# A change to a kernel

A Trainium2 kernel in raw Bass. Each change is traced through the code before it is run; then its result is given, and at the end why.

## The inputs

From the reference program:

~~~python
kernel_name = 'mk_vit_tower_d1_tok_img1024_r4_7b8331'
~~~

The reference program's inputs, by name, type and shape:

~~~text
x: float32 [8, 512, 256, 4]
L0_tok_weight: float32 [256, 4]
L0_tok_weighted_sum: float32 [256, 256]
L0_attn_qkv_w: float32 [768, 256]
L0_attn_qkv_b: float32 [768]
L0_attn_out_w: float32 [256, 256]
L0_attn_out_b: float32 [256]
L0_ffn_Wg: float32 [256, 8]
L0_ffn_bg: float32 [8]
L0_ffn_W1: float32 [8, 256, 1024]
L0_ffn_b1: float32 [8, 1024]
L0_ffn_W2: float32 [8, 1024, 256]
L0_ffn_b2: float32 [8, 256]
~~~

## The kernel

This version passes the check below. Parts that the changes do not touch are left out, as marked.

~~~python
from contextlib import ExitStack
import concourse.bass as bass
from concourse import mybir
F32 = mybir.dt.float32
F32R = mybir.dt.float32r
F16 = mybir.dt.float16
I32 = mybir.dt.int32
ALU = mybir.AluOpType
ACT = mybir.ActivationFunctionType
AX = mybir.AxisListType
P = 128
BATCHES = 8
TOKENS = 512
TT = TOKENS // P
D = 256
DK = D // P
TAPS = 4
XK = D * TAPS // P
HEADS = 16
HD = D // HEADS
GROUPS = HEADS // 4
QKV = 3 * D
EXPERTS = 8
HIDDEN = 1024
HM = HIDDEN // P
CHUNKS = EXPERTS * HM
LAG = 3
HBUFS = 4
UNITS = GROUPS * TT
LN_EPS = 1e-5
NORM_EPS = 1e-12
SCORE_SCALE = HD ** -0.5
ONE_BITS = 127 << 23
EXPONENT = 0x7F800000
RSQRT_GUESS = 0x5F3759DF
TOP = 2.0 ** 14
FLOOR = 2.0 ** -40
def attention_order(alone=False):
    steps = []
    for t in range(TT):
        steps += [(MIX[t - 1] - 0.05 if t else 0.3, "split", t), (MIX[t], "mix", t),
                  (9.0 + 1.5 * t, "ln1_turn", t), (10.55 + 1.5 * t, "qkv", t), (10.6 + 1.5 * t, "rotate", t),
                  (UNIT[max(t - 1, 0)] + 0.1 * min(t, 1), "unit", t), (UNIT[t] + 0.3, "stack", t)]
    steps += [(6.8, "ln1", 0), (15.7, "qk_norm", 0), (24.0, "out_bias", 0)]
    if alone:
        early = ["mix_weights 0", "split_half 0", "mix_weights 1", "split_half 1", "split 1", "split 2", "mix 0",
                 "split 3", "mix 1", "projections 0", "ln1_half 0", "mix 2", "mix 3", "ln1_turn 0", "ln1_turn 1",
                 "ln1_half 1", "qkv 0", "rotate 0", "ln1_turn 2", "qkv 1", "rotate 1", "ln1_turn 3", "qkv 2",
                 "rotate 2", "qkv 3", "rotate 3", "qk_norm 0", "unit 0", "unit 1", "stack 0", "unit 2", "stack 1",
                 "unit 3", "stack 2", "stack 3", "projections 1"]
        steps = [(0.1 * k, name.split()[0], int(name.split()[1])) for k, name in enumerate(early)]
        steps.append((30.0, "out_bias", 0))
    first = 25.6
    for n in range(2 * UNITS):
        steps.append((first + PACE * n, "scores", n))
    for u in range(UNITS):
        steps.append((first + PACE * min(2 * u + 3, 2 * UNITS) + 1e-6, "weigh", u))
    for g in range(GROUPS):
        steps += [(first + PACE * (8 * (g + 1) + 1) + 0.15, "out_copy", g),
                  (first + PACE * (8 * (g + 1) + 3) + 0.2, "out_turn", g)]
    tail = first + PACE * (2 * UNITS + 4) + 1
    for t in range(TT):
        steps += [(tail + t, "att_turn", t), (tail + t + 1.1, "project", t), (tail + 7.6 + 0.8 * t, "ln2_turn", t),
                  (tail + 8.5 + 0.8 * t, "logits", t)]
    steps += [(tail + 5.2, "ln2", 0), (tail + 11.2, "gates", 0), (tail + 12.7, "gates_turn", 0),
              (tail + 13.7, "bias2", 0)]
    steps.sort(key=lambda s: s[0])
    return steps
PACE = 0.66
MIX = [2.1, 3.5, 4.9, 6.3]
UNIT = [18.55, 19.4, 20.2, 21.0]
PIECES = 4
def bodies():
    attention = attention_order()
    prep = []
    for e in range(2, EXPERTS):
        start = HM * (e - 1)
        early = (-7.7, -4.0, 2.3, 3.1, 3.9, 4.7)
        late = (0.2, 1.2, 3.6, 4.3, 5.0, 5.8, 6.6)
        stages = [("maxima", 2 * e), ("maxima", 2 * e + 1)][e == 2:] + [("scales", e)]
        stages += [("parts", PIECES * e + p) for p in range(PIECES)]
        prep += [(start + at, *stage) for at, stage in zip(early if e == 2 else late, stages)]
    def merge(waiting, done=0):
        waiting, order = sorted(waiting, key=lambda s: s[0]), []
        for c in range(CHUNKS + LAG):
            if c < CHUNKS:
                if c >= done:
                    order.append(("f1", c))
                while waiting and waiting[0][0] < c + 0.5:
                    order.append(waiting.pop(0)[1:])
            else:
                while waiting:
                    order.append(waiting.pop(0)[1:])
            if c >= LAG:
                order.append(("f2", c - LAG))
                if (c - LAG) % HM == HM - 1:
                    order.append(("acc", (c - LAG) // HM))
            while waiting and waiting[0][0] < c + 1:
                order.append(waiting.pop(0)[1:])
        return order
    between = {("scores", 0): [("maxima", 0), ("maxima", 1), ("reduce", 0), ("scales", 0),
                               ("parts", 0), ("parts", 1), ("parts", 2), ("parts", 3)],
               ("scores", 12): [("maxima", 2), ("maxima", 3), ("reduce", 1), ("scales", 1), ("parts", 4), ("parts", 5)],
               ("scores", 20): [("parts", 6), ("parts", 7)], ("scores", 28): [("maxima", 4)],
               ("logits", TT - 1): [("f1", 0)],
               ("gates", 0): [("f1", 1)]}
    first = []
    for step in attention_order(alone=True):
        first += [step[1:]] + between.get(step[1:], [])
    return first, merge(attention + prep, done=2), merge(attention), merge([])
def exps_first(order):
    order = list(order)
    for k in range(len(order) - 1):
        if order[k][0] == "f1" and order[k + 1][0] == "scores":
            order[k], order[k + 1] = order[k + 1], order[k]
    return order
class Signal:
    def __init__(self, sem, per_batch):
        self.sem, self.per_batch = sem, per_batch
    def at(self, batch, count):
        return batch * self.per_batch + count
def wait(eng, signal, batch, count):
    value = signal.at(batch, count)
    if not (isinstance(value, int) and value <= 0):
        eng.wait_ge(signal.sem, value)
class Chain:
    def __init__(self, sem):
        self.sem, self.count = sem, 0
    def link(self, eng, ins):
        ins.then_inc(self.sem, 1)
        self.count += 1
        eng.wait_ge(self.sem, self.count)
def build(nc, x_t, mix_w, mix_sum_t, qkv_w_t, qkv_b, out_w_t, out_b, gate_w, gate_b, w1, b1_t, w2, b2,
          rope_cos, rope_sin, unit, out):
    first_order, second_order, merged, last_order = bodies()
    w1_parts = nc.dram_tensor("w1_parts", [EXPERTS, P, 2, DK, HIDDEN], F16, kind="Internal").ap()
    maxima_rows = nc.dram_tensor("maxima_rows", [EXPERTS - 2, P, 3], F32, kind="Internal").ap()
    w2_parts = nc.dram_tensor("w2_parts", [EXPERTS, P, 2, HM, D], F16, kind="Internal").ap()
    with ExitStack() as ctx:
        def sb(name, shape, dt=F32):
            return ctx.enter_context(nc.sbuf_tensor(name, shape, dt))
        def bank(name):
            return ctx.enter_context(nc.psum_tensor(name, [P, 512], F32))
        def two_banks(name):
            return ctx.enter_context(nc.psum_tensor(name, [P, 2, 512], F32))
        def sem(name):
            return ctx.enter_context(nc.semaphore(name))
        def signal(name, per_batch):
            return Signal(sem(name), per_batch)
        ident = sb("ident", [P, P])
        mix = sb("mix", [P, 2, XK, D], F32R)
        qkvw = sb("qkvw", [P, 2, DK, QKV], F32R)
        outw = sb("outw", [P, 2, DK, D], F32R)
        qkvb = sb("qkvb", [P, QKV])
# ... lines 155 to 173 left out
        qk = sb("qk", [P, TT, 2 * D])
        tmp_a = sb("tmp_a", [P, 2 * D])
        tmp_b = sb("tmp_b", [P, 2 * D])
        stack = sb("stack", [P, 2, HEADS, 4, HD], F16)
        qt = sb("qt", [P, HEADS // 2, TOKENS], F16)
        kt = sb("kt", [P, HEADS // 2, TOKENS], F16)
        v1 = sb("v1", [P, TT, HEADS, 2, HD])
        probs = [sb(f"probs{i}", [P, 4, TOKENS]) for i in range(2)]
        xh = sb("xh", [P, XK, P], F32R)
        xl = sb("xl", [P, XK, P], F32R)
        spare_w1 = w1s[1][:].rearrange("p a k n -> p (a k n)").bitcast(F32).rearrange("p (i k t) -> p i k t", i=2, t=P)
        odd_x = [[outw[:, i].rearrange("p k n -> p (k n)").rearrange("p (k t) -> p k t", t=P) for i in range(2)],
# ... lines 186 to 219 left out
        pow2 = sb("pow2", [P, 2])
        inv2 = sb("inv2", [P, 2])
        scl = sb("scl", [P, 2])
        both_s = two_banks("bank_s")
        bank_s = [both_s[:, i, :] for i in range(2)]
        bank_m = bank("bank_m")
        bank_o = bank("bank_o")
# ... lines 227 to 232 left out
        pool_consts = sem("pool_consts")
        b2_in = sem("b2_in")
        b2_made = Chain(sem("b2_made"))
        mix_in = [sem(f"mix_in{i}") for i in range(2)]
        proj_in = [sem(f"proj_in{i}") for i in range(2)]
        mix_made = [sem(f"mix_made{i}") for i in range(2)]
        set_hi = sem("set_hi")
        set_lo = sem("set_lo")
        raw_in = [sem(f"raw_in{i}") for i in range(2)]
        maxima = sem("maxima")
# ... lines 243 to 245 left out
        scales = sem("scales")
        scale_v = Chain(sem("scale_v"))
# ... lines 248 to 264 left out
        qkv_out = signal("qkv_out", 2 * TT)
        squared = signal("squared", TT)
        cosined = signal("cosined", TT)
        summed = signal("summed", TT)
        qk_unit = signal("qk_unit", TT)
        stack_hi = signal("stack_hi", 2 * TT)
        stack_ready = signal("stack_ready", 2 * TT)
        stack_turned = [signal(f"stack_turned{a}", 16 * TT) for a in range(2)]
        scored = signal("scored", 4 * UNITS)
        exped = signal("exped", 2 * UNITS)
        weighed = signal("weighed", UNITS)
        o_out = signal("o_out", GROUPS)
        o_turned = signal("o_turned", GROUPS)
        att_out = signal("att_out", GROUPS)
# ... lines 279 to 281 left out
        projected = signal("projected", TT)
# ... lines 283 to 292 left out
        gt_out = signal("gt_out", 1)
        b2_done = signal("b2_done", 2)
        att_v = Chain(sem("att_v"))
        accn_ready = signal("accn_ready", 2)
        z_ready = signal("z_ready", CHUNKS)
        h_hi = signal("h_hi", 2 * CHUNKS)
        h_lo = signal("h_lo", CHUNKS)
# ... lines 300 to 304 left out
        def x_rows(b, t):
            return spare_w1[:, t - 2] if b == 0 and t >= 2 else xraw[t % 2]
        def x_parts(b, t, half):
            return odd_x[half] if b == 0 and t % 2 else (xh[:, half_x[half]], xl[:, half_x[half]])
        def x_landed(eng, b, t):
            if b == 0 and t >= 2:
                eng.wait_ge(x_first[t - 2], 16)
            else:
                wait(eng, x_in[t % 2], b, 16 * (t // 2 + 1) - (16 if b else 0))
        def x_free(eng, b, t, half):
            back = 2 if b == 0 else 1
            if t >= back or b:
                wait(eng, x_used, b, 2 * (t - back) + half + 1)
        def score_banks(n, alone):
            return both_h if alone and n % 2 else both_s
        def qkv_banks(t, alone):
            return bank_h if alone and t % 2 else bank_s
        def stack_slots(t, a):
            stack_t = stacks[t % 2]
            high, low = ((stack_t[:, 0, :, 0:4:2, :], stack_t[:, 0, :, 1:4:2, :]) if a == 0 else
                         (stack_t[:, 1, :, 0:2, :], stack_t[:, 1, :, 2:4, :]))
            values = units_at[:, t % 2, a * D:(a + 1) * D].rearrange("p (h d) -> p h d", d=HD)
            return high, low, values.unsqueeze(2).broadcast_to([P, HEADS, 2, HD])
        def piece(p, part):
            half, quarter = divmod(p % PIECES, PIECES // 2)
            w = (w2s if half else w1s)[p // PIECES % 2]
            cut = slice(1024 * quarter, 1024 * (quarter + 1))
            return (w[:, part].rearrange("p k n -> p (k n)")[:, cut],
                    raw[:, 2048 * half:2048 * (half + 1)][:, cut], scl[:, half:half + 1])
        def run(eng, steps):
            def ordered(steps_):
                return exps_first(steps_) if eng is nc.scalar else steps_
            for stage, n in first_order:
                steps(stage, n, 0 if stage == "f1" else None, 0)
            for stage, n in ordered(second_order):
                steps(stage, n, 0, 1)
            for i in range(1, BATCHES - 1):
                for stage, n in ordered(merged):
                    steps(stage, n, i, i + 1)
            for stage, n in last_order:
                steps(stage, n, BATCHES - 1, None)
# ... lines 346 to 348 left out
        raw_qkv = spare_w2[:, 0:DK * QKV]
# ... lines 350 to 354 left out
        def make_mix(eng, half):
            rows = made.rearrange("p (k o) -> p k o", o=D)
            eng.wait_ge(mix_in[0], 32)
            if half:
                eng.wait_ge(mix_in[1], 16)
            for k in range(XK)[half_x[half]]:
                ins = eng.tensor_tensor(rows[:, k, :], sums[:, k % DK, :], taps[:, k // DK, :], ALU.mult)
            ins.then_inc(mix_made[half], 1)
        @block.sync
        def _(sp):
            def load_x(b, tiles):
                for t in tiles:
                    if b:
                        wait(sp, x_lo, b, 2 * (t - 1))
                        wait(sp, x_hi, b, 2 * (t - 1))
                    sp.dma_start(x_rows(b, t)[:], x_t[b * TT + t])\
                        .then_inc(x_first[t - 2] if b == 0 and t >= 2 else x_in[t % 2].sem, 16)
# ... lines 372 to 387 left out
            def load_raw_w1(e):
                if e:
                    sp.wait_ge(parts_lo, PIECES * (e - 1) + PIECES // 2)
                else:
                    sp.wait_ge(set_lo, 2)
                sp.dma_start(raw[:, 0:2048].rearrange("p (k n) -> p k n", k=DK),
                             w1[e].rearrange("(k p) n -> p k n", p=P)).then_inc(raw_in[0], 16)
            def load_raw_w2(e):
                if e:
                    sp.wait_ge(parts_lo, PIECES * e)
                sp.dma_start(raw[:, 2048:4096].rearrange("p (k n) -> p k n", k=HM),
                             w2[e].rearrange("(k p) n -> p k n", p=P)).then_inc(raw_in[1], 16)
            def share_maxima(e):
                sp.wait_ge(maxima, 3 * (e + 1))
                sp.dma_start(maxima_rows[e - 2], mx[:]).then_inc(maxima_out, 16)
                sp.wait_ge(maxima_out, 16 * (e - 1))
                sp.wait_ge(scales, e)
                wait(sp, b2_done, 1, 0)
                sp.dma_start(mxs, maxima_rows[e - 2].partition_broadcast(P)).then_inc(maxima_in, 16)
            def load_raw(e):
                load_raw_w1(e)
                load_raw_w2(e)
            def store_parts(e):
                sp.wait_ge(parts_hi, PIECES * (e + 1))
                sp.wait_ge(parts_lo, PIECES * (e + 1))
                sp.dma_start(w1_parts[e], w1s[e % 2][:]).then_inc(parts_out[e % 2], 16)
                sp.dma_start(w2_parts[e], w2s[e % 2][:]).then_inc(parts_out[e % 2], 16)
            def load_expert(b, e):
                s = e % 2
                wait(sp, z_ready, b, HM * (e - 1))
                sp.dma_start(w1s[s][:], w1_parts[e]).then_inc(w1_in[s].sem, 16)
                wait(sp, f2_done, b, HM * (e - 1))
                sp.dma_start(w2s[s][:], w2_parts[e]).then_inc(w2_in[s].sem, 16)
            def turn_stacks(b, tiles):
                for t in tiles:
                    for a in range(2):
                        wait(sp, stack_ready, b, 2 * t + a + 1)
                        if t == 0:
                            wait(sp, scored, b, 0)
                        else:
                            wait(sp, stack_turned[a], b, 16 * t)
                        sp.dma_start_transpose((qt, kt)[a][:, :, t * P:(t + 1) * P],
                                               stacks[t % 2][:, a].rearrange("p h s d -> p (h s d)"))\
                          .then_inc(stack_turned[a].sem, 16)
            def store(b):
                for half in range(2):
                    tiles = slice(TT // 2 * half, TT // 2 * (half + 1))
                    wait(sp, acc_done, b, EXPERTS * TT - TT // 2 * (1 - half))
                    sp.dma_start(out[b].rearrange("(t p) d -> p t d", p=P)[:, tiles], accs[b % 2][:, tiles])\
                      .then_inc(stored.sem, 16)
# ... lines 438 to 483 left out
        def _(pool):
            def steps(stage, n, fb, ab):
                if stage == "f1":
                    wait(pool, h_hi, fb, 2 * (n + 1))
                    wait(pool, f2_done, fb, n - HBUFS + 1)
                    pool.tensor_tensor(hl[n % HBUFS][:], h32[n % 2][:], hh[n % HBUFS][:], ALU.subtract)\
                        .then_inc(h_lo.sem, 1)
                elif stage == "rotate":
                    wait(pool, qkv_out, ab, 2 * n + 1)
                    wait(pool, summed, ab, n)
                    wait(pool, b2_done, ab, 0)
                    pool.tensor_tensor(tmp_a[:].rearrange("p (h d) -> p h d", d=HD),
                                       qk[:, n, :].rearrange("p (h d) -> p h d", d=HD),
                                       cos[:, n, :].unsqueeze(1).broadcast_to([P, 2 * HEADS, HD]), ALU.mult)\
                        .then_inc(cosined.sem, 1)
                elif stage == "reduce":
                    pool.wait_ge(maxima, 3 * (n + 1))
                    if n:
                        pool.wait_ge(scales, n)
                    pool.partition_all_reduce(mxr[:], mx[:], P, bass.bass_isa.ReduceOp.max).then_inc(maxima_all, 1)
                elif stage == "out_bias":
                    wait(pool, ln1_out, ab, TT)
                    if fb is None:
                        wait(pool, scored, ab, 2)
                    pool.tensor_tensor(resid[:], resid[:], outb[:].unsqueeze(1).broadcast_to([P, TT, D]),
                                       ALU.add).then_inc(resid_biased.sem, 1)
            pool.memset(v1[:, :, :, 1, :], 1.0).then_inc(pool_consts, 1)
            pool.wait_ge(consts_in, 16 * 8)
            run(pool, steps)
        @block.scalar
        def _(act):
            def copy(out_ap, in_ap):
                return act.activation(out_ap, in_ap, ACT.Copy)
            def split_x(b, t, halves):
                x_landed(act, b, t)
                for half in halves:
                    x_free(act, b, t, half)
                    copy(x_parts(b, t, half)[0], x_rows(b, t)[:, half_x[half]]).then_inc(x_hi.sem, 1)
            def steps(stage, n, fb, ab):
                if stage == "split":
# ... lines 524 to 533 left out
                elif stage == "ln1_turn":
                    wait(act, ln1_turned, ab, n + 1)
                    if n >= 2:
                        wait(act, qkv_done, ab, n - 1)
                    wait(act, projected, ab, 0)
                    copy(turned_h[:, n % 2], tile_ps[n % 2]).then_inc(ln1_hi.sem, 1)
                elif stage == "rotate":
                    wait(act, qkv_out, ab, 2 * n + 1)
                    wait(act, weighed, ab, 0)
                    act.activation(squares[n], qk[:, n, :], ACT.Square).then_inc(squared.sem, 1)
                elif stage == "stack":
                    wait(act, qk_unit, ab, n + 1)
                    for a in range(2):
                        wait(act, weighed, ab, 0)
                        if n >= 2:
                            wait(act, stack_turned[a], ab, 16 * (n - 1))
                        high, _, unit_qk = stack_slots(n, a)
                        copy(high, unit_qk).then_inc(stack_hi.sem, 1)
                elif stage == "scores":
                    u, half = divmod(n, 2)
                    if half == 0:
                        wait(act, weighed, ab, u - 1)
                    wait(act, scored, ab, 2 * n + 2)
                    act.activation(probs[u % 2][:, 2 * half:2 * half + 2, :], score_banks(n, fb is None)[:, :, :], ACT.Exp,
                                   scale=SCORE_SCALE).then_inc(exped.sem, 1)
                elif stage == "out_copy":
                    wait(act, weighed, ab, 4 * (n + 1))
                    wait(act, o_turned, ab, n)
                    copy(osb[:], bank_o[:, :]).then_inc(o_out.sem, 1)
                elif stage == "att_turn":
                    wait(act, att_turned, ab, n + 1)
                    if n >= 2:
                        wait(act, projected, ab, n - 1)
                    wait(act, qkv_done, ab, TT)
                    copy(turned_h[:, n % 2], tile_ps[n % 2]).then_inc(att_hi.sem, 1)
                elif stage == "ln2_turn":
                    wait(act, ln2_turned, ab, n + 1)
                    if n >= 2:
                        wait(act, gated, ab, n - 1)
                        wait(act, ln2_lo, ab, n - 1)
                    copy(wide[:, n % 2], tile_ps[n % 2]).then_inc(ln2_wide.sem, 1)
                    wait(act, z_ready, ab - 1, 0)
                    copy(x16s[ab % 2][:, 0, :, n * P:(n + 1) * P], tile_ps[n % 2]).then_inc(ln2_wide.sem, 1)
# ... lines 577 to 604 left out
        def _(pe):
            def parts(out_ap, high, low, w, lo_w, start=True, stop=True):
                n = len(high)
                for k in range(n):
                    pe.matmul(out_ap, high[k], w[k], start=start and k == 0, stop=False, skip_group_check=True)
                    pe.matmul(out_ap, high[k], lo_w[k], start=False, stop=False, skip_group_check=True)
                    last = pe.matmul(out_ap, low[k], w[k], start=False, stop=stop and k == n - 1,
                                     skip_group_check=True)
                return last
            def turn(signal_, t, source):
                for k in range(DK):
                    last = pe.transpose(tile_ps[t % 2][:, k, :], source(k), ident[:])
                last.then_inc(signal_.sem, 1)
            def steps(stage, n, fb, ab):
# ... lines 619 to 644 left out
                elif stage == "qkv":
# ... lines 646 to 648 left out
                    if fb is None and n >= 2:
                        wait(pe, qkv_out, ab, 2 * (n - 1))
                    elif fb is not None:
                        wait(pe, qkv_out, ab, 2 * n)
                    at_qk, at_v = qkv_banks(n, fb is None)
                    if n == 0 and fb is None:
                        pe.wait_ge(set_lo, 3)
                    high = [turned_h[:, n % 2, k, :] for k in range(DK)]
                    low = [turned_l[:, n % 2, k, :] for k in range(DK)]
                    parts(at_qk[:, :], high, low, [qkvw[:, 0, k, 0:2 * D] for k in range(DK)],
                          [qkvw[:, 1, k, 0:2 * D] for k in range(DK)])
                    last = parts(at_v[:, 0:D], high, low, [qkvw[:, 0, k, 2 * D:QKV] for k in range(DK)],
                                 [qkvw[:, 1, k, 2 * D:QKV] for k in range(DK)])
                    last.then_inc(qkv_done.sem, 1)
                elif stage == "scores":
                    (g, tile), half = divmod(n // 2, TT), n % 2
                    if n == 0:
                        for turned in stack_turned:
                            wait(pe, turned, ab, 16 * TT)
                        wait(pe, qkv_out, ab, 2 * TT)
                    wait(pe, exped, ab, n - (1 if fb is None else 0))
                    for j in range(2):
                        h = 4 * g + 2 * half + j
                        lo = 64 * j
                        pe.matmul(score_banks(n, fb is None)[:, j, :], kt[lo:lo + 64, h // 2, tile * P:(tile + 1) * P],
                                  qt[lo:lo + 64, h // 2, :], start=True, stop=True).then_inc(scored.sem, 1)
                elif stage == "weigh":
                    g, tile = divmod(n, TT)
                    wait(pe, exped, ab, 2 * (n + 1))
                    if n == 0:
                        wait(pe, qkv_out, ab, 2 * TT)
                        wait(pe, ln1_lo, ab, TT)
                        if fb is None:
                            pe.wait_ge(pool_consts, 1)
                    if tile == 0:
                        wait(pe, o_out, ab, g)
                    for j in range(4):
                        h = 4 * g + j
                        last = pe.matmul(bank_o[32 * j:32 * j + 32, :],
                                         v1[:, tile, h, :, :].rearrange("p s d -> p (s d)"),
                                         probs[n % 2][:, j, :], start=(tile == 0), stop=(tile == TT - 1),
                                         skip_group_check=True)
                    last.then_inc(weighed.sem, 1)
                elif stage == "out_turn":
                    wait(pe, o_out, ab, n + 1)
                    wait(pe, att_out, ab, n)
                    wait(pe, ln1_lo, ab, TT)
                    for t in range(TT):
                        last = pe.transpose(turn_ps[:, t, :], osb[:, t * P:(t + 1) * P], ident[:])
                    last.then_inc(o_turned.sem, 1)
                elif stage == "att_turn":
                    wait(pe, att_out, ab, GROUPS)
# ... lines 701 to 784 left out
        def _(dve):
            def rsqrt(v, cut):
                a, b, c = y1[:, cut], y2[:, cut], y3[:, cut]
                att_v.link(dve, dve.tensor_scalar(b.bitcast(I32), v.bitcast(I32), 1, None,
                                                  ALU.logical_shift_right))
                att_v.link(dve, dve.tensor_scalar(a.bitcast(I32), b.bitcast(I32), -1.0, float(RSQRT_GUESS),
                                                  ALU.mult, ALU.add))
                for _ in range(3):
                    att_v.link(dve, dve.scalar_tensor_tensor(b, a, -0.5, a, ALU.mult, ALU.mult))
                    att_v.link(dve, dve.tensor_tensor(c, b, v, ALU.mult))
                    att_v.link(dve, dve.scalar_tensor_tensor(a, c, 1.5, a, ALU.add, ALU.mult))
            def norm_scale(tiles):
                st, g, m, v = stats[:, tiles], gap[:, tiles], mean[:, tiles], var[:, tiles]
                dve.tensor_tensor(g, st[:, :, 0, 1], st[:, :, 1, 1], ALU.subtract)
                dve.tensor_tensor(m, st[:, :, 0, 1], st[:, :, 1, 1], ALU.add)
                att_v.link(dve, dve.tensor_tensor(v, st[:, :, 0, 2], st[:, :, 1, 2], ALU.add))
                dve.tensor_scalar(m, m, 0.5, None, ALU.mult)
                dve.tensor_scalar(v, v, 1.0 / D, LN_EPS, ALU.mult, ALU.add)
                att_v.link(dve, dve.scalar_tensor_tensor(g, g, 0.25, g, ALU.mult, ALU.mult))
                att_v.link(dve, dve.tensor_tensor(v, v, g, ALU.add))
                rsqrt(v, tiles)
            def split_x(b, t, halves):
                x_landed(dve, b, t)
                for half in halves:
                    high, low = x_parts(b, t, half)
                    wait(dve, x_hi, b, 2 * t + half + 1)
                    x_free(dve, b, t, half)
                    dve.tensor_tensor(low, x_rows(b, t)[:, half_x[half]], high.bitcast(F32), ALU.subtract)\
                        .then_inc(x_lo.sem, 1)
            def steps(stage, n, fb, ab):
# ... lines 815 to 818 left out
                elif stage == "mix_weights":
# ... lines 820 to 824 left out
                    dve.tensor_tensor(flat_mix[1][:, half_mix[n]], made[:, half_mix[n]],
                                      flat_mix[0][:, half_mix[n]].bitcast(F32), ALU.subtract).then_inc(set_lo, 1)
                elif stage == "projections":
                    w, cut = ((qkvw, raw_qkv), (outw, raw_out))[n]
                    high, low = (w[:, part].rearrange("p k n -> p (k n)") for part in range(2))
                    dve.wait_ge(set_hi, 3 + n)
                    dve.tensor_tensor(low, cut, high.bitcast(F32), ALU.subtract).then_inc(set_lo, 1)
                elif stage == "mix":
                    wait(dve, x_used, ab, 2 * (n + 1))
# ... lines 834 to 836 left out
                elif stage == "ln1":
# ... lines 838 to 840 left out
                    for t in range(TT):
                        dve.tensor_scalar(normed[:, t, :], resid[:, t, :], mean[:, t:t + 1], y1[:, t:t + 1],
                                          ALU.subtract, ALU.mult).then_inc(ln1_out.sem, 1)
                elif stage == "ln1_half":
                    wait(dve, mixed_out, ab, TT * (n + 1))
# ... lines 846 to 858 left out
                elif stage == "qkv":
                    wait(dve, qkv_done, ab, n + 1)
                    if n == 0:
                        wait(dve, weighed, ab, 0)
                    at_qk, at_v = qkv_banks(n, fb is None)
                    dve.tensor_tensor(qk[:, n, :], at_qk[:, :], qkvb[:, 0:2 * D], ALU.add).then_inc(qkv_out.sem, 1)
                    dve.tensor_tensor(v1[:, n, :, 0, :], at_v[:, 0:D].rearrange("p (h d) -> p h d", d=HD),
                                      qkvb[:, 2 * D:QKV].rearrange("p (h d) -> p h d", d=HD), ALU.add)\
                       .then_inc(qkv_out.sem, 1)
                elif stage == "rotate":
                    row = qk[:, n, :]
                    wait(dve, qkv_out, ab, 2 * n + 1)
                    pairs = row.rearrange("p (h f two) -> p h f two", f=HD // 2, two=2)
                    swapped = tmp_b[:].rearrange("p (h f two) -> p h f two", f=HD // 2, two=2)
                    sines = sin[:, n, :].rearrange("p (f two) -> p f two", two=2)
# ... lines 874 to 880 left out
                    dve.tensor_reduce(ss[:, n, :], squares[n].rearrange("p (h d) -> p h d", d=HD), AX.X, ALU.add)\
                       .then_inc(summed.sem, 1)
                elif stage == "qk_norm":
                    wait(dve, summed, ab, TT)
                    flat = ss[:].rearrange("p t h -> p (t h)")
                    att_v.link(dve, dve.tensor_scalar(flat, flat, NORM_EPS * NORM_EPS, None, ALU.max))
                    rsqrt(flat, slice(0, TT * 2 * HEADS))
                elif stage == "unit":
# ... lines 889 to 893 left out
                    dve.tensor_tensor(units_at[:, n % 2, :].rearrange("p (h d) -> p h d", d=HD),
                                      qk[:, n, :].rearrange("p (h d) -> p h d", d=HD), scale, ALU.mult)\
                       .then_inc(qk_unit.sem, 1)
                elif stage == "stack":
                    wait(dve, qk_unit, ab, n + 1)
                    for a in range(2):
                        high, low, unit_qk = stack_slots(n, a)
                        wait(dve, stack_hi, ab, 2 * n + a + 1)
                        if n >= 2:
                            wait(dve, stack_turned[a], ab, 16 * (n - 1))
                        dve.tensor_tensor(low, unit_qk, high, ALU.subtract).then_inc(stack_ready.sem, 1)
                elif stage == "out_turn":
                    wait(dve, o_turned, ab, n + 1)
                    rows = bank_m[:, :].rearrange("p (t j d) -> p t j d", t=TT, j=4)
                    att_v.link(dve, dve.reciprocal(rc[:], rows[:, :, :, HD]))
                    if n == 0:
                        wait(dve, att_turned, ab, 0)
                    dve.tensor_tensor(att[:, :, n * 4 * HD:(n + 1) * 4 * HD].rearrange("p t (j d) -> p t j d", d=HD),
                                      rows[:, :, :, 0:HD], rc[:].unsqueeze(3).broadcast_to([P, TT, 4, HD]),
                                      ALU.mult).then_inc(att_out.sem, 1)
                elif stage == "att_turn":
                    wait(dve, att_hi, ab, n + 1)
                    if n >= 2:
                        wait(dve, projected, ab, n - 1)
                    dve.tensor_tensor(turned_l[:, n % 2], tile_ps[n % 2], turned_h[:, n % 2].bitcast(F32),
                                      ALU.subtract)\
# ... lines 920 to 982 left out
                        dve.scalar_tensor_tensor(acc[:, t, :], bank_f[t // 2][:, t % 2 * D:(t % 2 + 1) * D],
                                                 gw[:, t, n:n + 1], acc[:, t, :], ALU.mult, ALU.add)\
                           .then_inc(acc_done.sem, 1)
                elif stage == "maxima":
                    e, second = divmod(n, 2)
                    dve.wait_ge(raw_in[second], 16 * (e + 1))
                    if e > 2:
# ... lines 990 to 992 left out
                    if not second:
                        dve.tensor_reduce(mx[:, 2:3], b1raw[:, e, :], AX.X, ALU.max, apply_absolute_value=True)\
                           .then_inc(maxima, 1)
                    dve.tensor_reduce(mx[:, second:second + 1], raw[:, 2048 * second:2048 * (second + 1)], AX.X,
                                      ALU.max, apply_absolute_value=True).then_inc(maxima, 1)
                elif stage == "scales":
                    make_scales(n)
                elif stage == "parts":
                    high, _, _ = piece(n, 0)
                    low, cut, scale = piece(n, 1)
                    if n < 2 * PIECES:
                        dve.tensor_scalar(high, cut, scale, None, ALU.mult).then_inc(parts_hi, 1)
                    dve.wait_ge(parts_hi, n + 1)
                    dve.scalar_tensor_tensor(low, cut, scale, high, ALU.mult, ALU.subtract).then_inc(parts_lo, 1)
            def stack_b2():
                dve.wait_ge(b2_in, 16 * 3)
                dve.wait_ge(consts_in, 16 * 8)
                b2_made.link(dve, dve.tensor_copy(b2sb[:], b2raw[:]))
                dve.tensor_reduce(b2low[:], ident[0:3 * EXPERTS, 2 * EXPERTS:3 * EXPERTS], AX.X, ALU.add)
                b2_made.link(dve, dve.scalar_tensor_tensor(b2raw[:], b2sb[:].bitcast(F32), -2.0, b2raw[:],
                                                           ALU.mult, ALU.add))
                b2_made.link(dve, dve.scalar_tensor_tensor(b2sb[:], b2raw[:], b2low[:], b2sb[:].bitcast(F32),
                                                           ALU.mult, ALU.add))
# ... lines 1016 to 1036 left out
_OUTS = [((8, 512, 256), "float32")]
def _rope_tables(np):
    pos = np.arange(TOKENS, dtype=np.float32)
    half = HD // 2
    inv = (np.float32(1.0) / np.power(np.float32(2500), np.arange(half, dtype=np.float32) / np.float32(half)))
    theta = (pos[:, None] * inv.astype(np.float32)[None, :]).astype(np.float32)
    s, c = np.sin(theta), np.cos(theta)
    cos = np.repeat(c, 2, axis=1)
    sin = np.stack([-s, s], axis=-1).reshape(TOKENS, HD)
    return [np.ascontiguousarray(a.reshape(TT, P, HD).transpose(1, 0, 2)).astype(np.float32) for a in (cos, sin)]
def kernel(**inputs):
# ... lines 1048 to 1074 left out
    for name, a in laid.items():
        a = _np.ascontiguousarray(a)
        arrays[f"in_{name}_dram"] = a
        args.append(nc.dram_tensor(f"in_{name}_dram", a.shape, _mybir.dt.from_np(a.dtype), kind="ExternalInput").ap())
    for n, (shape, dtype) in enumerate(_OUTS):
        dt = _mybir.dt.from_np(_np.dtype(dtype))
        args.append(nc.dram_tensor(f"out_{n}_dram", shape, dt, kind="ExternalOutput").ap())
# ... lines 1082 to 1086 left out
~~~

## The check

Each version is built for the chip and then run in the instruction-level simulator with its race detector on. The run must end, and the outputs must be finite and agree with the reference within bounds. A version can fail by a data race, a semaphore race, a deadlock, NaN or inf, wrong values, a read of memory that it has not written, or a refusal by the build. The simulator fills memory that was never written with NaN and refuses most reads of bytes that still belong to an earlier tile.

## Change 1, to the kernel above

~~~diff
--- before.py
+++ after.py
@@ -50,15 +50,15 @@
                  "unit 3", "stack 2", "stack 3", "projections 1"]
         steps = [(0.1 * k, name.split()[0], int(name.split()[1])) for k, name in enumerate(early)]
         steps.append((30.0, "out_bias", 0))
-    first = 25.6
+    first, behind = 25.6, 0 if alone else 1
     for n in range(2 * UNITS):
-        steps.append((first + PACE * n, "scores", n))
+        steps += [(first + PACE * n, "scores", n), (first + PACE * (n + 0.8), "halves", n)]
     for u in range(UNITS):
-        steps.append((first + PACE * min(2 * u + 3, 2 * UNITS) + 1e-6, "weigh", u))
+        steps.append((first + PACE * min(2 * u + 3 + behind, 2 * UNITS + behind) + 1e-6, "weigh", u))
     for g in range(GROUPS):
-        steps += [(first + PACE * (8 * (g + 1) + 1) + 0.15, "out_copy", g),
-                  (first + PACE * (8 * (g + 1) + 3) + 0.2, "out_turn", g)]
-    tail = first + PACE * (2 * UNITS + 4) + 1
+        steps += [(first + PACE * (8 * (g + 1) + 1 + behind) + 0.15, "out_copy", g),
+                  (first + PACE * (8 * (g + 1) + 3 + behind) + 0.2, "out_turn", g)]
+    tail = first + PACE * (2 * UNITS + 4 + behind) + 1
     for t in range(TT):
         steps += [(tail + t, "att_turn", t), (tail + t + 1.1, "project", t), (tail + 7.6 + 0.8 * t, "ln2_turn", t),
                   (tail + 8.5 + 0.8 * t, "logits", t)]
@@ -72,7 +72,7 @@
 PIECES = 4
 def bodies():
     attention = attention_order()
-    prep = []
+    prep = [(3.4, "v_scaled", 0)]
     for e in range(2, EXPERTS):
         start = HM * (e - 1)
         early = (-7.7, -4.0, 2.3, 3.1, 3.9, 4.7)
@@ -98,14 +98,14 @@
             while waiting and waiting[0][0] < c + 1:
                 order.append(waiting.pop(0)[1:])
         return order
-    between = {("scores", 0): [("maxima", 0), ("maxima", 1), ("reduce", 0), ("scales", 0),
+    between = {("scores", 0): [("v_max", 0), ("maxima", 0), ("maxima", 1), ("reduce", 0), ("scales", 0),
                                ("parts", 0), ("parts", 1), ("parts", 2), ("parts", 3)],
                ("scores", 12): [("maxima", 2), ("maxima", 3), ("reduce", 1), ("scales", 1), ("parts", 4), ("parts", 5)],
                ("scores", 20): [("parts", 6), ("parts", 7)], ("scores", 28): [("maxima", 4)],
                ("logits", TT - 1): [("f1", 0)],
                ("gates", 0): [("f1", 1)]}
     first = []
-    for step in attention_order(alone=True):
+    for step in [s for s in attention_order(alone=True) if s[1] != "halves"]:
         first += [step[1:]] + between.get(step[1:], [])
     return first, merge(attention + prep, done=2), merge(attention), merge([])
 def exps_first(order):
@@ -177,8 +177,13 @@
         stack = sb("stack", [P, 2, HEADS, 4, HD], F16)
         qt = sb("qt", [P, HEADS // 2, TOKENS], F16)
         kt = sb("kt", [P, HEADS // 2, TOKENS], F16)
-        v1 = sb("v1", [P, TT, HEADS, 2, HD])
+        v16 = sb("v16", [P, 2, TT, HEADS, 2, HD], F16)
+        v32 = v16[:].rearrange("p a t h s d -> p (a t h s d)").bitcast(F32)\
+            .rearrange("p (t h s d) -> p t h s d", t=TT, h=HEADS, s=2)
         probs = [sb(f"probs{i}", [P, 4, TOKENS]) for i in range(2)]
+        halves = [p[:].rearrange("p j t -> p (j t)").bitcast(F16).rearrange("p (s j t) -> p s j t", s=2, j=4)
+                  for p in probs]
+        exps = [qk[:, 2 * i:2 * i + 2, :] for i in range(2)]
         xh = sb("xh", [P, XK, P], F32R)
         xl = sb("xl", [P, XK, P], F32R)
         spare_w1 = w1s[1][:].rearrange("p a k n -> p (a k n)").bitcast(F32).rearrange("p (i k t) -> p i k t", i=2, t=P)
@@ -220,6 +225,10 @@
         pow2 = sb("pow2", [P, 2])
         inv2 = sb("inv2", [P, 2])
         scl = sb("scl", [P, 2])
+        vmx = sb("vmx", [P, DK])
+        vmxr = sb("vmxr", [P, DK])
+        vbound = sb("vbound", [P, 2])
+        vscl = sb("vscl", [P, 2])
         both_s = two_banks("bank_s")
         bank_s = [both_s[:, i, :] for i in range(2)]
         bank_m = bank("bank_m")
@@ -236,6 +245,9 @@
         mix_in = [sem(f"mix_in{i}") for i in range(2)]
         proj_in = [sem(f"proj_in{i}") for i in range(2)]
         mix_made = [sem(f"mix_made{i}") for i in range(2)]
+        v_max = sem("v_max")
+        v_max_all = sem("v_max_all")
+        v_scaled = sem("v_scaled")
         set_hi = sem("set_hi")
         set_lo = sem("set_lo")
         raw_in = [sem(f"raw_in{i}") for i in range(2)]
@@ -272,6 +284,8 @@
         stack_turned = [signal(f"stack_turned{a}", 16 * TT) for a in range(2)]
         scored = signal("scored", 4 * UNITS)
         exped = signal("exped", 2 * UNITS)
+        high_even = signal("high_even", UNITS)
+        halved = signal("halved", 2 * UNITS)
         weighed = signal("weighed", UNITS)
         o_out = signal("o_out", GROUPS)
         o_turned = signal("o_turned", GROUPS)
@@ -293,6 +307,7 @@
         gt_out = signal("gt_out", 1)
         b2_done = signal("b2_done", 2)
         att_v = Chain(sem("att_v"))
+        half_v = Chain(sem("half_v"))
         accn_ready = signal("accn_ready", 2)
         z_ready = signal("z_ready", CHUNKS)
         h_hi = signal("h_hi", 2 * CHUNKS)
@@ -496,6 +511,13 @@
                                        qk[:, n, :].rearrange("p (h d) -> p h d", d=HD),
                                        cos[:, n, :].unsqueeze(1).broadcast_to([P, 2 * HEADS, HD]), ALU.mult)\
                         .then_inc(cosined.sem, 1)
+                elif stage == "v_scaled":
+                    wait(pool, weighed, 0, UNITS)
+                    pool.memset(v16[:, 0, :, :, 1, :], 1.0)
+                    pool.memset(v16[:, 1, :, :, 1, :], 0.0).then_inc(pool_consts, 1)
+                elif stage == "v_max":
+                    pool.wait_ge(v_max, 1)
+                    pool.partition_all_reduce(vmxr[:], vmx[:], P, bass.bass_isa.ReduceOp.max).then_inc(v_max_all, 1)
                 elif stage == "reduce":
                     pool.wait_ge(maxima, 3 * (n + 1))
                     if n:
@@ -507,7 +529,7 @@
                         wait(pool, scored, ab, 2)
                     pool.tensor_tensor(resid[:], resid[:], outb[:].unsqueeze(1).broadcast_to([P, TT, D]),
                                        ALU.add).then_inc(resid_biased.sem, 1)
-            pool.memset(v1[:, :, :, 1, :], 1.0).then_inc(pool_consts, 1)
+            pool.memset(v32[:, :, :, 1, :], 1.0).then_inc(pool_consts, 1)
             pool.wait_ge(consts_in, 16 * 8)
             run(pool, steps)
         @block.scalar
@@ -551,11 +573,21 @@
                         copy(high, unit_qk).then_inc(stack_hi.sem, 1)
                 elif stage == "scores":
                     u, half = divmod(n, 2)
-                    if half == 0:
+                    if half == 0 and ab == 0:
                         wait(act, weighed, ab, u - 1)
                     wait(act, scored, ab, 2 * n + 2)
-                    act.activation(probs[u % 2][:, 2 * half:2 * half + 2, :], score_banks(n, fb is None)[:, :, :], ACT.Exp,
-                                   scale=SCORE_SCALE).then_inc(exped.sem, 1)
+                    if ab == 0:
+                        terms = probs[u % 2][:, 2 * half:2 * half + 2, :]
+                    else:
+                        wait(act, qk_unit, ab, TT)
+                        wait(act, halved, ab - 1, n - 1)
+                        terms = exps[n % 2]
+                    act.activation(terms, score_banks(n, fb is None)[:, :, :], ACT.Exp, scale=SCORE_SCALE)\
+                       .then_inc(exped.sem, 1)
+                    if ab and half == 0:
+                        wait(act, exped, ab, n + 1)
+                        wait(act, weighed, ab, u - 1)
+                        copy(halves[u % 2][:, 0, 0:2, :], terms).then_inc(high_even.sem, 1)
                 elif stage == "out_copy":
                     wait(act, weighed, ab, 4 * (n + 1))
                     wait(act, o_turned, ab, n)
@@ -652,7 +684,9 @@
                         wait(pe, qkv_out, ab, 2 * n)
                     at_qk, at_v = qkv_banks(n, fb is None)
                     if n == 0 and fb is None:
-                        pe.wait_ge(set_lo, 3)
+                        pe.wait_ge(set_lo, 4)
+                    elif n == 0 and ab == 1:
+                        pe.wait_ge(v_scaled, 1)
                     high = [turned_h[:, n % 2, k, :] for k in range(DK)]
                     low = [turned_l[:, n % 2, k, :] for k in range(DK)]
                     parts(at_qk[:, :], high, low, [qkvw[:, 0, k, 0:2 * D] for k in range(DK)],
@@ -674,7 +708,12 @@
                                   qt[lo:lo + 64, h // 2, :], start=True, stop=True).then_inc(scored.sem, 1)
                 elif stage == "weigh":
                     g, tile = divmod(n, TT)
-                    wait(pe, exped, ab, 2 * (n + 1))
+                    if ab == 0:
+                        wait(pe, exped, ab, 2 * (n + 1))
+                    else:
+                        wait(pe, halved, ab - 1, 2 * (n + 1))
+                    if n == 0 and ab == 1:
+                        pe.wait_ge(pool_consts, 2)
                     if n == 0:
                         wait(pe, qkv_out, ab, 2 * TT)
                         wait(pe, ln1_lo, ab, TT)
@@ -682,12 +721,18 @@
                             pe.wait_ge(pool_consts, 1)
                     if tile == 0:
                         wait(pe, o_out, ab, g)
-                    for j in range(4):
-                        h = 4 * g + j
-                        last = pe.matmul(bank_o[32 * j:32 * j + 32, :],
-                                         v1[:, tile, h, :, :].rearrange("p s d -> p (s d)"),
-                                         probs[n % 2][:, j, :], start=(tile == 0), stop=(tile == TT - 1),
-                                         skip_group_check=True)
+                    if ab == 0:
+                        passes = [(v32[:, tile], probs[n % 2])]
+                    else:
+                        v_high, v_low = v16[:, 0, tile], v16[:, 1, tile]
+                        p_high, p_low = halves[n % 2][:, 0], halves[n % 2][:, 1]
+                        passes = [(v_high, p_high), (v_low, p_high), (v_high, p_low)]
+                    for k, (v, p) in enumerate(passes):
+                        for j in range(4):
+                            last = pe.matmul(bank_o[32 * j:32 * j + 32, :],
+                                             v[:, 4 * g + j].rearrange("p s d -> p (s d)"), p[:, j, :],
+                                             start=(tile == 0 and k == 0),
+                                             stop=(tile == TT - 1 and k == len(passes) - 1), skip_group_check=True)
                     last.then_inc(weighed.sem, 1)
                 elif stage == "out_turn":
                     wait(pe, o_out, ab, n + 1)
@@ -825,6 +870,9 @@
                     dve.tensor_tensor(flat_mix[1][:, half_mix[n]], made[:, half_mix[n]],
                                       flat_mix[0][:, half_mix[n]].bitcast(F32), ALU.subtract).then_inc(set_lo, 1)
                 elif stage == "projections":
+                    if n == 1:
+                        dve.tensor_reduce(vmx[:], raw_qkv.rearrange("p (k n) -> p k n", k=DK)[:, :, 2 * D:QKV], AX.X,
+                                          ALU.max, apply_absolute_value=True).then_inc(v_max, 1)
                     w, cut = ((qkvw, raw_qkv), (outw, raw_out))[n]
                     high, low = (w[:, part].rearrange("p k n -> p (k n)") for part in range(2))
                     dve.wait_ge(set_hi, 3 + n)
@@ -862,12 +910,21 @@
                         wait(dve, weighed, ab, 0)
                     at_qk, at_v = qkv_banks(n, fb is None)
                     dve.tensor_tensor(qk[:, n, :], at_qk[:, :], qkvb[:, 0:2 * D], ALU.add).then_inc(qkv_out.sem, 1)
-                    dve.tensor_tensor(v1[:, n, :, 0, :], at_v[:, 0:D].rearrange("p (h d) -> p h d", d=HD),
-                                      qkvb[:, 2 * D:QKV].rearrange("p (h d) -> p h d", d=HD), ALU.add)\
+                    if ab == 0:
+                        dve.tensor_tensor(v32[:, n, :, 0, :], at_v[:, 0:D].rearrange("p (h d) -> p h d", d=HD),
+                                          qkvb[:, 2 * D:QKV].rearrange("p (h d) -> p h d", d=HD), ALU.add)\
+                           .then_inc(qkv_out.sem, 1)
+                        return
+                    values = tmp_b[:, 0:D]
+                    wait(dve, summed, ab, n)
+                    half_v.link(dve, dve.tensor_tensor(values, at_v[:, 0:D], qkvb[:, 2 * D:QKV], ALU.add))
+                    values = values.rearrange("p (h d) -> p h d", d=HD)
+                    half_v.link(dve, dve.tensor_copy(v16[:, 0, n, :, 0, :], values))
+                    dve.tensor_tensor(v16[:, 1, n, :, 0, :], values, v16[:, 0, n, :, 0, :], ALU.subtract)\
                        .then_inc(qkv_out.sem, 1)
                 elif stage == "rotate":
                     row = qk[:, n, :]
-                    wait(dve, qkv_out, ab, 2 * n + 1)
+                    wait(dve, qkv_out, ab, 2 * n + 2)
                     pairs = row.rearrange("p (h f two) -> p h f two", f=HD // 2, two=2)
                     swapped = tmp_b[:].rearrange("p (h f two) -> p h f two", f=HD // 2, two=2)
                     sines = sin[:, n, :].rearrange("p (f two) -> p f two", two=2)
@@ -902,6 +959,16 @@
                         if n >= 2:
                             wait(dve, stack_turned[a], ab, 16 * (n - 1))
                         dve.tensor_tensor(low, unit_qk, high, ALU.subtract).then_inc(stack_ready.sem, 1)
+                elif stage == "halves":
+                    u, half = divmod(n, 2)
+                    high, low = (halves[u % 2][:, part, 2 * half:2 * half + 2, :] for part in range(2))
+                    wait(dve, weighed, ab, u - 1)
+                    if half:
+                        wait(dve, exped, ab, n + 1)
+                        half_v.link(dve, dve.tensor_copy(high, exps[n % 2]))
+                    else:
+                        wait(dve, high_even, ab - 1, u + 1)
+                    dve.tensor_tensor(low, exps[n % 2], high, ALU.subtract).then_inc(halved.sem, 1)
                 elif stage == "out_turn":
                     wait(dve, o_turned, ab, n + 1)
                     rows = bank_m[:, :].rearrange("p (t j d) -> p t j d", t=TT, j=4)
@@ -983,6 +1050,8 @@
                         dve.scalar_tensor_tensor(acc[:, t, :], bank_f[t // 2][:, t % 2 * D:(t % 2 + 1) * D],
                                                  gw[:, t, n:n + 1], acc[:, t, :], ALU.mult, ALU.add)\
                            .then_inc(acc_done.sem, 1)
+                elif stage == "v_scaled":
+                    scale_values()
                 elif stage == "maxima":
                     e, second = divmod(n, 2)
                     dve.wait_ge(raw_in[second], 16 * (e + 1))
@@ -1004,6 +1073,28 @@
                         dve.tensor_scalar(high, cut, scale, None, ALU.mult).then_inc(parts_hi, 1)
                     dve.wait_ge(parts_hi, n + 1)
                     dve.scalar_tensor_tensor(low, cut, scale, high, ALU.mult, ALU.subtract).then_inc(parts_lo, 1)
+            def scale_values():
+                link = scale_v.link
+                b_v = qkvb[:, 2 * D:QKV]
+                dve.wait_ge(v_max_all, 1)
+                dve.tensor_reduce(vbound[:, 1:2], b_v, AX.X, ALU.max, apply_absolute_value=True)
+                link(dve, dve.tensor_tensor(vbound[:, 0:1], vmxr[:, 0:1], vmxr[:, 1:2], ALU.max))
+                link(dve, dve.scalar_tensor_tensor(vbound[:, 0:1], vbound[:, 0:1], float(D), vbound[:, 1:2],
+                                                   ALU.mult, ALU.add))
+                link(dve, dve.tensor_scalar(vbound[:, 0:1], vbound[:, 0:1], FLOOR, None, ALU.max))
+                link(dve, dve.tensor_scalar(vbound[:, 0:1].bitcast(I32), vbound[:, 0:1].bitcast(I32), EXPONENT, None,
+                                            ALU.bitwise_and))
+                link(dve, dve.tensor_scalar(vbound[:, 1:2].bitcast(I32), vbound[:, 0:1].bitcast(I32), -1.0,
+                                            float(2 * ONE_BITS), ALU.mult, ALU.add))
+                dve.tensor_scalar(vscl[:, 1:2], vbound[:, 0:1], 1.0 / TOP, None, ALU.mult)
+                link(dve, dve.tensor_scalar(vscl[:, 0:1], vbound[:, 1:2], TOP, None, ALU.mult))
+                wait(dve, projected, 0, TT)
+                for part in range(2):
+                    w_v, w_o = qkvw[:, part, :, 2 * D:QKV], outw[:, part]
+                    dve.tensor_scalar(w_v, w_v.bitcast(F32), vscl[:, 0:1], None, ALU.mult)
+                    dve.tensor_scalar(w_o, w_o.bitcast(F32), vscl[:, 1:2], None, ALU.mult)
+                dve.tensor_scalar(b_v, b_v, vscl[:, 0:1], None, ALU.mult).then_inc(v_scaled, 1)
+                dve.wait_ge(v_scaled, 1)
             def stack_b2():
                 dve.wait_ge(b2_in, 16 * 3)
                 dve.wait_ge(consts_in, 16 * 8)
~~~

### Trace

1. Inventory, in diff order.
- `attention_order`: adds "halves" steps; `behind` shifts weigh/out_copy/out_turn/tail by one PACE outside the first body. The `early` list is unchanged.
- `bodies`: "v_scaled" at 3.4 in the second body; ("v_max", 0) after scores 0 in the first; "halves" filtered from the first.
- Buffers: `v1` becomes `v16` [P,2,TT,HEADS,2,HD] fp16 with fp32 view `v32`; `halves` views `probs`; `exps` views `qk`; small `vmx`, `vmxr`, `vbound`, `vscl`.
- Semaphores: `v_max`, `v_max_all`, `v_scaled`, `high_even`, `halved`, `half_v`.
- Pool: memsets of `v16` in v_scaled, an all-reduce of `vmx`, initial memset through `v32`.
- Scalar: scores writes `exps` for batches 1 and up and copies even halves to fp16.
- PE: qkv 0 waits `set_lo` 4 (was 3) in the first body and `v_scaled` 1 in batch 1; weigh takes three fp16 passes from batch 1.
- DVE: `v_max` reduce in projections 1; qkv splits v; rotate waits 2n+2; halves; `scale_values`.

2. Size and views. `v1` took 4*16*2*16*4 = 8192 bytes per partition. `v16` takes 2*4*16*2*16*2 = 8192. The four new small tiles hold 32 bytes of data. `probs` is 4*512*4 = 8192 bytes and `halves` is 2*4*512 fp16, also 8192. `exps[i]` is [P,2,512] fp32, two rows of `qk`, matching `score_banks` [P,2,512]. Shapes agree.

3. The changed `set_lo` count. Does the value 4 arrive before PE needs it? PE, first body, stage qkv n=0, `fb is None`: `pe.wait_ge(set_lo, 4)`. Printed increments of `set_lo`: mix_weights 0 and 1, one each through `.then_inc(set_lo, 1)`; projections 0 and 1, one each. `load_raw_w1(0)` waiting `set_lo` 2 fits the two mix halves, and `set_hi, 3 + n` shows the parallel count: two for mix, then one per projection. So 3 is reached by projections 0 and 4 only by projections 1.

4. DVE's position at that moment. `early` reads mix_weights 0, mix_weights 1, ..., projections 0, ln1_half 0, mix 2, mix 3, ln1_turn 0, ln1_turn 1, ln1_half 1, qkv 0, rotate 0, ..., stack 3, projections 1. Keys are 0.1*k, so the sort keeps this order, and `run` hands it to every compute engine. The Trainium skill's VectorE queue is strict FIFO, so DVE meets qkv 0 before projections 1.

5. Following it. DVE at qkv 0 executes `wait(dve, qkv_done, ab, n + 1)`, that is `qkv_done` >= 1. Its only printed increment is PE's `last.then_inc(qkv_done.sem, 1)` at the end of PE qkv 0, behind `pe.wait_ge(set_lo, 4)`. At that point `set_lo` stands at 3. PE waits for DVE projections 1; DVE waits for PE qkv 0. Neither advances.

6. Can anything break the cycle? Another increment of `set_lo` would have to sit in omitted lines. DVE lines 820-824 are in mix_weights, and one extra increment there would contradict the old wait of 3 as the guard of the first projection. The diff adds `.then_inc(v_max, 1)` in projections, not `set_lo`. `projections 1` is not moved: its line appears as unchanged context, and it has reason to be late, since `odd_x` lies in `outw` and the raw parts are loaded separately. Does the wait value get bypassed? It is a direct `pe.wait_ge`, so not through the `wait` helper's value <= 0 exemption. `if n == 0 and fb is None` is true: in the first body `run` gives `fb` 0 only to "f1". The cycle holds on every schedule.

7. Other places, briefly: `v_max`. DVE increments it in projections 1; Pool waits in v_max after scores 0, later in the list. `v_max_all` 1 precedes `scale_values`, in the second body. `raw_qkv` is still in `spare_w2` at projections 1, where parts 0 comes only later. Order is sound by itself.

8. `exps` over `qk`. ACT waits `qk_unit` TT before the first Exp write, and `halved` n-1 before reuse of slot n%2. For n=2: `halved` at (ab-1)*32+1 covers halves 0, whose subtract reads `exps[0]`; the slot is free. The ACT copy of even n waits `exped` n+1 and its own queue places it before the next Exp in that slot, and halves n waits `high_even`, so `halved` n implies the copy is finished. Closed.

9. `halves` over `probs`. ACT and DVE both wait `weighed` u-1 before writing slot u%2; for u=2 that is weigh 0 done after 1, so the slot is read out. PE weigh waits `halved` 2(n+1). Issue order: weigh n sits at 2n+4 PACE, halves 2n+1 at 2n+1.8, earlier. At u=15 weigh is at 33, halves 31 at 31.8. No cycle here.

10. `tmp_b` in qkv. `wait(dve, summed, ab, n)` covers rotate n-1's use, and `half_v` links order add, copy and subtract. Rotate n then waits `qkv_out` 2n+2, so the subtract's read of `values` precedes overwriting. Closed by that line.

11. Pool memsets of `v16`. Only the second carries `pool_consts`; `pe.wait_ge(pool_consts, 2)` rests on it for both. Each core finishes its share of the first before the second by the GPSIMD rule, so the increment covers both there. The race detector's view is uncertain, but this lies in batch 1, long after step 5's point.

12. `scale_values`: DVE waits `projected` TT of batch 0 before rewriting `qkvw` and `outw`, and PE qkv 0 of batch 1 waits `v_scaled`. `make_scales` is unprinted; its shared `scale_v` chain counts through one object.

13. Weighing. The one fault that is certain is the circular wait of step 5, met in batch 0 before any attention work. The run is expected to stop with PE on `set_lo` >= 4 at value 3 and DVE on `qkv_done` >= 1 at value 0.

Verdict before the run: it deadlocks (chance of passing: 4 in 100).

### Result

The version deadlocked.

~~~text
DeadlockException: Deadlock detected!
simulate(): machine quiescent with 35 timeline(s) still parked — deadlock:
  core 0 I-22865: parked on SemWait { wait: SyncWait { sync_type: semaphore, id: 144, ant_name: Some("qkv_done"), wait_mode: sem_ge_imm, wait_value: Some(1), wait_reg: None }, receive_overhead_ns: 7 }
  core 0 I-2420: parked on SemWait { wait: SyncWait { sync_type: semaphore, id: 145, ant_name: Some("qkv_out"), wait_mode: sem_ge_imm, wait_value: Some(1), wait_reg: None }, receive_overhead_ns: 8 }
  core 0 I-709: parked on SemWait { wait: SyncWait { sync_type: semaphore, id: 145, ant_name: Some("qkv_out"), wait_mode: sem_ge_imm, wait_value: Some(1), wait_reg: None }, receive_overhead_ns: 35 }
  core 0 I-7396: parked on SemWait { wait: SyncWait { sync_type: semaphore, id: 114, ant_name: Some("set_lo"), wait_mode: sem_ge_imm, wait_value: Some(4), wait_reg: None }, receive_overhead_ns: 29 }
[cut]
~~~

## Trying a fix

Step 5 found it: I-7396 is PE parked on `set_lo` >= 4, I-22865 fits DVE's `qkv_done` >= 1; the `qkv_out` waits follow, and the message is cut. PE needs only the third increment, from `projections 0`, so the wait must return to 3.

~~~diff
--- before.py
+++ after.py
@@ -685,5 +685,5 @@
                     at_qk, at_v = qkv_banks(n, fb is None)
                     if n == 0 and fb is None:
-                        pe.wait_ge(set_lo, 4)
+                        pe.wait_ge(set_lo, 3)
                     elif n == 0 and ab == 1:
                         pe.wait_ge(v_scaled, 1)
~~~

Count 3 is reached by `projections 0`, ahead of DVE's `qkv 0`, so PE can issue the matmuls that raise `qkv_done`. `outw` is needed only in `project`, after DVE has passed `projections 1`. Nothing new is allocated. The remaining risk is a fault that the early stop hid: the late read of `raw_qkv`, whose storage has unprinted users, or the fp16 bounds. The printed waits around `exps`, `halves` and `v16` appear closed, so a pass is likely. Chance of passing: 85 in 100.

The patched version passed the check.

The run confirms the restored count: with 3 the check passes, batch 1's new fp16 path included; it was not run on a chip. The patch cures the circular wait and gives up no overlap or other part of the change. The forecast's "`outw` is needed only in `project`" is too wide: `odd_x` views `outw`, and `scale_values` rewrites it. That "project" is its use as weights rests on left-out lines.

## Why change 1 failed

A threshold must be reachable from the increments that precede any wait on the waiter's own result. The kernel's `early` list, followed by every compute engine, sets that order. Before the change, the count of 3 covered both mix halves and the `qkvw` split that this matmul reads. A chip would be harmed too (not run): the Trainium skill's PSUM page calls VectorE's queue strict FIFO, so "projections 1" could not pass the blocked step.

The trace in hindsight. Steps 3 to 5 decided it. Step 6 judges the partly left-out mix_weights lines by inference, and the parked `set_lo` wait bears it out. Step 9's numbers hold on a recount: by `PACE * (n + 0.8)`, halves 2n+1 falls at 2n+1.8, and the last weigh at min(34, 33) = 33. The failing run never reached the batch 1 lines of steps 8 to 12; the patched version keeps them and passed, which fits step 11's reading of the two memsets.

To carry over. When a change raises a semaphore threshold, count the increments issued before the waiter's partner blocks, in the step list each in-order engine follows; if the extra increment sits behind a wait on the waiter's own result, the engines deadlock.
